# A change to a kernel

A Trainium2 kernel in Tile for eight cores. Each change is traced through the code before it is run; then its result is given, and at the end why.

## The inputs

From the reference program:

~~~python
kernel_name = 'mk_macaron_d1_jaxref_r2_6da5e8'
~~~

The reference program's inputs, by name, type and shape, before any split over the cores:

~~~text
L0_attn_x: bfloat16 [8, 1024, 512]
L0_attn_Wq: bfloat16 [512, 512]
L0_attn_bq: bfloat16 [512]
L0_attn_Wk: bfloat16 [512, 512]
L0_attn_bk: bfloat16 [512]
L0_attn_Wv: bfloat16 [512, 512]
L0_attn_bv: bfloat16 [512]
L0_attn_Wo: bfloat16 [512, 512]
L0_attn_bo: bfloat16 [512]
L0_ffn_w_router: bfloat16 [512, 32]
L0_ffn_w_gate: bfloat16 [32, 512, 512]
L0_ffn_w_up: bfloat16 [32, 512, 512]
L0_ffn_w_down: bfloat16 [32, 512, 512]
~~~

## The kernel

This version passes the check below. Parts that the changes do not touch are left out, as marked.

~~~python
import numpy as np
import concourse.bass as bass
import concourse.tile as tile
from concourse import mybir, replica_groups
from concourse.replica_groups import CoreAddress
F32 = mybir.dt.float32
F16 = mybir.dt.float16
BF16 = mybir.dt.bfloat16
I32 = mybir.dt.int32
U32 = mybir.dt.uint32
ALU = mybir.AluOpType
ACT = mybir.ActivationFunctionType
AX = mybir.AxisListType
GROUPS = [list(range(8))]
T, D, E, C = 8192, 512, 32, 320
MS = 108
CS = 3 * MS
EPS = 1e-5
# ... lines 19 to 25 left out
def _consts():
    p = np.arange(128)
    j = np.arange(8)
    c = np.arange(CS)
    slot = (c % MS) * 3 + c // MS
    slot = np.where(slot < C, slot, -1)
    e = np.arange(E)
    f32 = np.concatenate(
        [
            np.tile(e - 64.0, (128, 1)),
            np.tile((e % 4) * 8 * CS + (e // 4) * CS, (128, 1)),
        ],
# ... lines 38 to 44 stand in the diff
        [
            (p[:, None] < p[None, :]),
            np.ones((128, 128)),
            np.eye(128),
            np.tile(slot, (128, 1)),
            tid1,
            tid2,
            np.tile(e - 64.0, (128, 8)),
# ... lines 53 to 55 left out
    ).astype(np.float16)
    r, a = p[:32] // 4, p[:32] % 4
    s4 = (a[:, None] == np.arange(4)[None, :]).astype(np.float16)
    sel = np.concatenate([s4, s4 * (1024.0 * r[:, None])], 1).astype(np.float16)
    mask = np.repeat((np.arange(8)[None, :] < np.arange(8)[:, None])[:, :, None], 128, 2)
    inv = 1.0 / 10000.0 ** (np.arange(0, 32, 2, dtype=np.float32) / 32)
    fr = np.arange(1024, dtype=np.float32)[None, :] * inv[:, None]
    ang = np.tile(fr, (8, 1))
    rope = np.stack([np.cos(ang), np.sin(ang)], 1).astype(np.float16)
    return f32, f16, sel, mask.astype(np.float16), rope
def kernel(tc, ins, outs):
    nc = tc.nc
    from contextlib import ExitStack
    x_in = ins["L0_attn_x"]
    xflat = x_in.rearrange("b t d -> (b t) d") if hasattr(x_in, "rearrange") else x_in[:, :, :].rearrange("b t d -> (b t) d")
    out = outs[0]
    pid = nc.partition_id()
    cf32, cf16, csel, cmask, crope = _consts()
    import ml_dtypes
    with ExitStack() as st:
# ... lines 76 to 81 stand in the diff
                out=x0[:, 4 * h : 4 * h + 4, :],
                in_=x_in[bass.ds(pid, 1), 512 * h : 512 * h + 512, :].rearrange("b (j p) d -> p (b j) d", p=128),
            )
        kf16 = cp.tile([128, cf16.shape[1]], F16, name="kf16")
        nc.scalar.dma_start(out=kf16[:], in_=nc.inline_tensor(cf16, name="kf16c")[:, :])
        wr = cp.tile([128, 4, E], BF16, name="wr")
        nc.scalar.dma_start(out=wr[:], in_=ins["L0_ffn_w_router"][:, :].rearrange("(k p) e -> p k e", p=128))
        kf32 = cp.tile([128, 64], F32, name="kf32")
        nc.scalar.dma_start(out=kf32[:], in_=nc.inline_tensor(cf32, name="kf32c")[:, :])
        ksel = cp.tile([32, 8], F16, name="ksel")
        nc.scalar.dma_start(out=ksel[:], in_=nc.inline_tensor(csel, name="kselc")[:, :])
        kmask = cp.tile([8, 128], F16, name="kmask")
        nc.sync.dma_start(
            out=kmask[:],
            in_=nc.inline_tensor(cmask, name="kmaskc")[bass.ds(pid, 1), :, :].rearrange("b r p -> (b r) p"),
        )
        U, ones, ident = kf16[:, 0:128], kf16[:, 128:256], kf16[:, 256:384]
        slotc = kf16[:, 384 : 384 + CS]
        tids = [kf16[:, 384 + CS + 256 * i : 384 + CS + 256 * (i + 1)] for i in range(2)]
        o = 384 + CS + 512
        eio = kf16[:, o : o + 256].rearrange("p (j e) -> p j e", e=E)
        perm = kf16[:, o + 256 : o + 384]
        rbase = kf32[:, 32:64].unsqueeze(1).to_broadcast([128, 8, 32])
# ... lines 105 to 158 stand in the diff
                scalar1=-0.5,
                scalar2=1597463007.0,
# ... lines 161 to 173 stand in the diff
                    in0=src(i),
                    scalar1=mv[:rows, i, 0:1],
                    scalar2=y[:rows, i : i + 1],
# ... lines 177 to 182 stand in the diff
                for k in range(4):
                    nc.tensor.transpose(
                        pt[:, k, :rows], src[:rows, i, 128 * k : 128 * k + 128], ident[:rows, :rows]
                    )
                eng = nc.scalar.copy if i % 2 == 0 else nc.vector.tensor_copy
# ... lines 188 to 241 stand in the diff
                for s in range(1, 8):
                    nc.tensor.matmul(
                        prb[:, s * E : 256], lhsT=ones, rhs=OHf[:, : (8 - s) * E], start=False, stop=False
                    )
                nc.tensor.matmul(
                    pr,
                    lhsT=kmask[:],
                    rhs=call[:].unsqueeze(1).to_broadcast([8, 8, E]),
# ... lines 250 to 252 left out
                LT = sp.tile([128, 8, E], F16, name=f"LT{l}")
                nc.vector.tensor_tensor(
                    out=LT[:], in0=OH[:], in1=tids[l].rearrange("p (j e) -> p j e", e=E), op=ALU.mult
                )
                t2 = sp.tile([128, 8, E], F32, name=f"t2{l}")
                nc.vector.tensor_tensor(
                    out=t2[:], in0=pr.rearrange("p (j e) -> p j e", e=E), in1=OH[:], op=ALU.mult
                )
# ... lines 261 to 267 stand in the diff
                    )
                    nc.tensor.matmul(
                        ptab[0:32, 0:CS], lhsT=LT[:, j, :], rhs=OP[:, j, :], start=(j == 0), stop=(j == 7)
                    )
                tab = sp.tile([32, CS], F16, name=f"tab{l}")
                nc.vector.tensor_copy(out=tab[:], in_=ptab[0:32, 0:CS])
                tin = sp.tile([32, CS], F16, name=f"tin{l}")
                with tc.collective(replica_groups=GROUPS, shared_outs=[tin[:]], sems=1) as cc:
                    inc = cc.remote_dma_broadcast_einops(
                        tin[:], tab[:], remote_sem=cc.sems[0], rearrange="R (S a) f -> S (R a) f"
                    )
                    cc.wait_inc(cc.sems[0], inc, acquire=[tin[:]])
                ind = sp.tile([32, CS], F16, name=f"ind{l}")
                nc.vector.tensor_scalar(out=ind[:], in0=tin[:], scalar1=1.0, scalar2=None, op0=ALU.min)
                pib = bank("yp")
                pidx = pib[:, 0:12].rearrange("p (i a) -> p i a", a=4)
                for i in range(3):
                    cols = slice(i * MS, (i + 1) * MS)
                    nc.tensor.matmul(pidx[:MS, i, :], lhsT=tin[:, cols], rhs=ksel[:, 0:4], start=True, stop=False)
                    nc.tensor.matmul(pidx[:MS, i, :], lhsT=ind[:, cols], rhs=ksel[:, 4:8], start=False, stop=True)
                gi = sp.tile([128, 3, 4], I32, name=f"gi{l}")
                nc.vector.tensor_scalar(
                    out=gi[:MS], in0=pidx[:MS], scalar1=-1.0, scalar2=0.0, op0=ALU.add, op1=ALU.max
                )
# ... lines 292 to 304 stand in the diff
                gate = sp.tile([128, 8], F32, name=f"gate{l}")
                nc.vector.tensor_reduce(out=gate[:], in_=L[:], axis=AX.X, op=ALU.add)
                nc.vector.reciprocal(out=gate[:], in_=gate[:])
                acc = sp.tile([128, 8], F32, name=f"acc{l}")
                nc.vector.tensor_scalar(
                    out=acc[:], in0=pos[:], scalar1=float(C), scalar2=0.5, op0=ALU.is_lt, op1=ALU.mult
                )
                nc.vector.tensor_tensor(out=gate[:], in0=gate[:], in1=acc[:], op=ALU.mult)
                nc.vector.tensor_tensor(out=t2[:], in0=OH[:], in1=rbase, op=ALU.mult)
                rowf = sp.tile([128, 8], F32, name=f"rowf{l}")
                nc.vector.tensor_reduce(out=rowf[:], in_=t2[:], axis=AX.X, op=ALU.add)
                posc = sp.tile([128, 8], F32, name=f"posc{l}")
                nc.vector.tensor_scalar(
                    out=posc[:], in0=pos[:], scalar1=float(C - 1), scalar2=None, op0=ALU.min
                )
                nc.vector.tensor_tensor(out=rowf[:], in0=rowf[:], in1=posc[:], op=ALU.add)
                rowi = sp.tile([128, 8], I32, name=f"rowi{l}")
                nc.vector.tensor_copy(out=rowi[:], in_=rowf[:])
                yv = ytab[l][:, :].rearrange("(a r p i) d -> a r p (i d)", a=4, r=8, i=3)
# ... lines 324 to 332 stand in the diff
                    transpose_tiles(pp, xgn, 3, MS, xT, lambda i: MS * i)
                    hT = hp.tile([128, 4, CS], BF16, name="hT")
                    for mf in range(4):
                        gp = bank("gp")
                        up = bank("up")
                        for w, ps in ((wg, gp), (wu, up)):
                            for k in range(4):
                                nc.tensor.matmul(
                                    ps[:, 0:CS],
                                    lhsT=w[:, a, k, 128 * mf : 128 * mf + 128],
                                    rhs=xT[:, k, :],
                                    start=(k == 0),
                                    stop=(k == 3),
                                )
                        sg = hp.tile([128, CS], BF16, name="sg")
                        nc.scalar.activation(out=sg[:], in_=gp[:, 0:CS], func=ACT.Silu)
                        nc.vector.tensor_tensor(out=hT[:, mf, :], in0=up[:, 0:CS], in1=sg[:], op=ALU.mult)
                    yS = hp.tile([128, 3, D], BF16, name="yS")
# ... lines 351 to 357 stand in the diff
                                start=(k == 0),
# ... lines 359 to 371 stand in the diff
                        out=gy[:, j, :],
                        out_offset=None,
                        in_=ytab[l][:, :],
                        in_offset=bass.IndirectOffsetOnAxis(ap=rowi[:, j : j + 1], axis=0),
                    )
                    fin(j, gy, gate)
# ... lines 378 to 421 stand in the diff
                    for k in range(4):
                        nc.tensor.matmul(
                            pm[:],
                            lhsT=wT[n][:, k, 128 * g : 128 * g + 128],
                            rhs=xaT[:, k, cs],
                            start=(k == 0),
                            stop=(k == 3),
                        )
                    q0 = wk.tile([128, 512], F16, name="q0")
                    nc.scalar.activation(
                        out=q0[:], in_=pm[:], func=ACT.Identity, bias=bqkf[:, bi, g : g + 1], scale=1.0
                    )
                    pr = pp.tile([128, 512], F32, name="pr")
                    nc.tensor.matmul(pr[:], lhsT=perm, rhs=q0[:], start=True, stop=True)
                    ta = wk.tile([128, 512], F16, name="ta")
                    tb = wk.tile([128, 512], F16, name="tb")
                    nc.vector.tensor_tensor(out=ta[:], in0=q0[:], in1=cossin[:, 0, cs], op=ALU.mult)
                    nc.vector.tensor_tensor(out=tb[:], in0=pr[:], in1=cossin[:, 1, cs], op=ALU.mult)
                    nc.vector.tensor_tensor(out=dst[:, g, cs], in0=ta[:], in1=tb[:], op=ALU.add)
                for h in range(2):
                    qk("k", kT, 1, 0, h)
                for h in range(2):
                    qk("q", qT, 0, 0, h)
# ... lines 445 to 451 stand in the diff
                            rhs=kT[32 * hd : 32 * hd + 32, 0, 512 * h : 512 * h + 512],
                            start=True,
                            stop=True,
                            tile_position=(32 * hd, 0),
                        )
                        nc.vector.tensor_reduce(
                            out=mx[:, 2 * hd + h : 2 * hd + h + 1], in_=ps[:], axis=AX.X, op=ALU.max
                        )
                m4 = ap_.tile([128, 4], F32, name="m4")
                nc.vector.tensor_reduce(
                    out=m4[:], in_=mx[:].rearrange("p (a b) -> p a b", b=2), axis=AX.X, op=ALU.max
                )
                m1 = ap_.tile([128, 1], F32, name="m1")
# ... lines 465 to 491 stand in the diff
                    qc, g, kp = steps[n]
                    cs = slice(256 * qc, 256 * qc + 256)
                    sl = [pss.tile([128, 2, 2, 256], F32, name="s2") for _ in range(2)]
                    for kk in range(2):
                        kt = 2 * kp + kk
                        for hd in range(4):
                            r0 = 32 * hd
                            nc.tensor.matmul(
                                sl[hd // 2][:, hd % 2, kk, :],
                                lhsT=kT[r0 : r0 + 32, g, 128 * kt : 128 * kt + 128],
                                rhs=qT[r0 : r0 + 32, g, cs],
# ... lines 503 to 507 left out
                    for s in sl:
                        P = pP.tile([128, 2, 2, 256], BF16, name="P")
                        nc.scalar.activation(out=P[:], in_=s[:], func=ACT.Exp, bias=cneg[:, 0:1], scale=sc)
                        P_of[n].append(P)
                def accum(n):
                    qc, g, kp = steps[n]
                    cs = slice(256 * qc, 256 * qc + 256)
                    if kp == 0:
                        av_of[g] = psa.tile([128, 2, 256], F32, name="av")
                    av = av_of[g]
                    P = P_of.pop(n)
                    for w in range(2):
                        for kk in range(2):
                            kt = 2 * kp + kk
                            for hd in range(4):
                                r0 = 32 * hd
                                hc = 128 * g + r0
                                nc.tensor.matmul(
                                    av[r0 : r0 + 32, w, :],
                                    lhsT=v[:, kt, hc : hc + 32] if w == 0 else ones[:, 0:32],
                                    rhs=P[hd // 2][:, hd % 2, kk, :],
                                    start=(w == 0 and kt == 0),
                                    stop=(w == 1 and kt == 7),
# ... lines 531 to 573 stand in the diff
            return halves[h][:]
        node = lambda arm, r: replica_groups.logical_to_physical_core_id(
            arm.logical - arm.logical % 8 + r, arm.node_id_4
        )
        shared = [t[:] for t in lands + halves]
        with tc.collective(replica_groups=GROUPS, shared_outs=shared, sems=2) as cc:
            for arm in tc.SwitchCoreId([mybir.EngineType.Pool], n=128):
                r = arm.logical % 8
                masks = [replica_groups.get_dma_mask_from_physical(node(arm, s), node(arm, 0)) for s in range(8)]
                dst = CoreAddress.from_physical(node(arm, 0))
                if not r:
                    cc.wait_entry_barrier(synchronizes=shared)
                for h in range(2):
                    if r:
                        cc.remote_dma(
                            slot(r, h).rearrange("p j d -> p (j d)"),
                            fo[:, 4 * h : 4 * h + 4, :].rearrange("p j d -> p (j d)"),
                            remote_sem=cc.sems[h],
                            pid=dst.pnc,
                            routing_id=dst.rid,
                            dma_engine_mask=masks[r],
                        )
                    else:
                        cc.wait_inc(
                            cc.sems[h],
                            sum(bin(x).count("1") for x in masks[1:]),
                            acquire=[slot(s, h) for s in range(1, 8)],
                        )
        with tc.If(pid == 0):
            for h in range(2):
                for r in range(8):
                    src = fo[:, 4 * h : 4 * h + 4, :] if r == 0 else slot(r, h)
                    nc.sync.dma_start(
                        out=out[r, 512 * h : 512 * h + 512, :].rearrange("(j p) d -> p j d", p=128), in_=src
                    )
~~~

## The check

Each version is built for the chip and then run in the instruction-level simulator with its race detector on. The run must end, and the outputs must be finite and agree with the reference within bounds. A version can fail by a data race, a semaphore race, a deadlock, NaN or inf, wrong values, a read of memory that it has not written, or a refusal by the build. The simulator fills memory that was never written with NaN and refuses most reads of bytes that still belong to an earlier tile. Tile gives a tile its slot at its first write; tiles of one tag take their slots in the order in which the code first writes them, while other ready work may be reordered; a deadlock over slots is found when the kernel is built. The race detector takes semaphore waits and drains, with what follows from them, as order. Queue order serves between TensorE's matmuls and transposes, except in the row-tile case below; on another engine it does not order a compute instruction's write after an earlier compute instruction's read, whatever the distance. It also counts as data races, when nothing orders them, two engines on one PSUM bank and 32-partition quadrant, reads included; two matmuls from different row tiles of one tiling mode into one bank and quadrant; and two Pool instructions in which different Q7 cores both read or both write the same 16 partitions, the cores being counted from each operand's start partition. A wait on an engine's compute instruction covers its earlier compute instructions. Most reads of SBUF or PSUM bytes last written under another tensor's name are refused, padding included.

## Change 1, to the kernel above

~~~diff
--- before.py
+++ after.py
@@ -38,7 +38,7 @@
         1,
     ).astype(np.float32)
     tid1 = np.repeat(j[None, :] * 128 + p[:, None] + 1, E, axis=1)
-    tid2 = np.repeat(p[:, None] * 8 + j[None, :] + 1, E, axis=1)
+    tid2 = np.repeat((j // 2)[None, :] * 256 + p[:, None] * 2 + (j % 2)[None, :] + 1, E, axis=1)
     perm = np.where((p[None, :] % 32 < 16) & (p[:, None] == p[None, :] + 16), -1.0, 0.0)
     perm = perm + ((p[None, :] % 32 >= 16) & (p[:, None] == p[None, :] - 16))
     f16 = np.concatenate(
@@ -76,6 +76,8 @@
         cp = st.enter_context(tc.tile_pool(name="const", bufs=1))
         wp = st.enter_context(tc.tile_pool(name="wts", bufs=1))
         big = st.enter_context(tc.tile_pool(name="big", bufs=1))
+        xpool = st.enter_context(tc.tile_pool(name="xpool", bufs=1))
+        lnp = st.enter_context(tc.tile_pool(name="lnp", bufs=2))
         x0 = big.tile([128, 8, D], BF16, name="x0")
         for h in range(2):
             nc.sync.dma_start(
@@ -105,54 +107,80 @@
         wg = wp.tile([128, 4, 4, D], BF16, name="wg")
         wu = wp.tile([128, 4, 4, D], BF16, name="wu")
         wd = wp.tile([128, 4, 4, D], BF16, name="wd")
-        for a in range(4):
+        def load_expert(a, w, n):
+            nc.sync.dma_start(
+                out=w[:, a, :, :], in_=ins[f"L0_ffn_w_{n}"][a, :, :].rearrange("(k p) f -> p k f", p=128)
+            )
+        for a in range(2):
             for w, n in ((wg, "gate"), (wu, "up"), (wd, "down")):
+                load_expert(a, w, n)
+        wnat = xpool.tile([128, 4, 4, D], BF16, name="x2")
+        identb = cp.tile([128, 128], BF16, name="identb")
+        bqk = cp.tile([128, 2, 4], BF16, name="bqk")
+        brow = cp.tile([128, 2, D], BF16, name="brow")
+        cossin = cp.tile([128, 2, 1024], F16, name="cossin")
+        bqkf = cp.tile([128, 2, 4], F32, name="bqkf")
+        epst = cp.tile([128, 1], F32, name="epst")
+        nc.vector.memset(epst[:], EPS)
+        wT = {n: wp.tile([128, 4, D], BF16, name=f"wT{n}") for n in ("q", "k", "v", "o")}
+        def late_loads(after):
+            for a in range(2, 4):
+                for w, n in ((wg, "gate"), (wu, "up"), (wd, "down")):
+                    after(w[0:1, a, 0, 0:1])
+                    load_expert(a, w, n)
+            for i, n in enumerate(("q", "k", "v", "o")):
+                after(wnat[0:1, i, 0, 0:1])
                 nc.sync.dma_start(
-                    out=w[:, a, :, :], in_=ins[f"L0_ffn_w_{n}"][a, :, :].rearrange("(k p) f -> p k f", p=128)
-                )
-        wnat = {}
-        natpool = st.enter_context(tc.tile_pool(name="nat", bufs=1))
-        for n in ("q", "k", "v", "o"):
-            wnat[n] = natpool.tile([128, 4, D], BF16, name=f"wn{n}")
-            nc.sync.dma_start(out=wnat[n][:], in_=ins[f"L0_attn_W{n}"][:, :].rearrange("(k p) d -> p k d", p=128))
-        identb = cp.tile([128, 128], BF16, name="identb")
-        nc.sync.dma_start(
-            out=identb[:], in_=nc.inline_tensor(np.eye(128).astype(ml_dtypes.bfloat16), name="identbc")[:, :]
-        )
-        bqk = cp.tile([128, 2, 4], BF16, name="bqk")
-        nc.sync.dma_start(out=bqk[:, 0, :], in_=ins["L0_attn_bq"][:].rearrange("(k p) -> p k", p=128))
-        nc.sync.dma_start(out=bqk[:, 1, :], in_=ins["L0_attn_bk"][:].rearrange("(k p) -> p k", p=128))
-        brow = cp.tile([128, 2, D], BF16, name="brow")
-        nc.sync.dma_start(out=brow[:, 0, :], in_=ins["L0_attn_bv"][:].unsqueeze(0).to_broadcast([128, D]))
-        nc.sync.dma_start(out=brow[:, 1, :], in_=ins["L0_attn_bo"][:].unsqueeze(0).to_broadcast([128, D]))
-        cossin = cp.tile([128, 2, 1024], F16, name="cossin")
-        nc.sync.dma_start(out=cossin[:], in_=nc.inline_tensor(crope, name="ropec")[:, :, :])
-        bqkf = cp.tile([128, 2, 4], F32, name="bqkf")
-        wT = {n: wp.tile([128, 4, D], BF16, name=f"wT{n}") for n in ("q", "k", "v", "o")}
+                    out=wnat[:, i, :, :], in_=ins[f"L0_attn_W{n}"][:, :].rearrange("(k p) d -> p k d", p=128)
+                )
+            after(identb[0:1, 0:1])
+            nc.sync.dma_start(
+                out=identb[:], in_=nc.inline_tensor(np.eye(128).astype(ml_dtypes.bfloat16), name="identbc")[:, :]
+            )
+            after(cossin[0:1, 0, 0:1])
+            nc.sync.dma_start(out=cossin[:], in_=nc.inline_tensor(crope, name="ropec")[:, :, :])
+            after(brow[0:1, 0, 0:1])
+            nc.sync.dma_start(out=brow[:, 0, :], in_=ins["L0_attn_bv"][:].unsqueeze(0).to_broadcast([128, D]))
+            after(brow[0:1, 1, 0:1])
+            nc.sync.dma_start(out=brow[:, 1, :], in_=ins["L0_attn_bo"][:].unsqueeze(0).to_broadcast([128, D]))
+            for i, n in enumerate(("bq", "bk")):
+                after(bqk[0:1, i, 0:1])
+                nc.sync.dma_start(out=bqk[:, i, :], in_=ins[f"L0_attn_{n}"][:].rearrange("(k p) -> p k", p=128))
         def prep_weights(pp):
-            for i, n in enumerate(("q", "k", "v", "o")):
+            for i, n in enumerate(("v", "k", "q", "o")):
                 for kd in range(4):
                     pt = pp.tile([128, D], BF16, name="ptr")
                     for ko in range(4):
                         nc.tensor.transpose(
                             pt[:, 128 * ko : 128 * ko + 128],
-                            wnat[n][:, ko, 128 * kd : 128 * kd + 128],
+                            wnat[:, "qkvo".index(n), ko, 128 * kd : 128 * kd + 128],
                             identb[:],
                         )
                     eng = nc.vector.tensor_copy if kd % 2 else nc.scalar.copy
                     eng(out=wT[n][:, kd, :], in_=pt[:])
             nc.vector.tensor_copy(out=bqkf[:], in_=bqk[:])
-        def layernorm(sp, src, n, rows, dst, tagp):
-            st6 = sp.tile([128, n, 6], F32, name=f"st6{tagp}")
-            mv = sp.tile([128, n, 2], F32, name=f"mv{tagp}")
+        def stats(src, n, rows, tagp):
+            st6 = lnp.tile([128, n, 6], F32, name=f"st6{tagp}")
+            mv = lnp.tile([128, n, 2], F32, name=f"mv{tagp}")
             for i in range(n):
                 nc.vector.bn_stats(out=st6[:rows, i, :], in_=src(i))
             for i in range(n):
                 nc.vector.bn_aggr(out=mv[:rows, i, :], in_=st6[:rows, i, :])
-            v = sp.tile([128, n], F32, name=f"lv{tagp}")
-            y = sp.tile([128, n], F32, name=f"ly{tagp}")
-            t = sp.tile([128, n], F32, name=f"lt{tagp}")
+            return mv
+        def rstd_act(mv, n, rows, tagp):
+            y = lnp.tile([128, n], F32, name=f"ly{tagp}")
+            nc.scalar.activation(out=y[:rows], in_=mv[:rows, :, 1], func=ACT.Sqrt, bias=epst[:rows, 0:1], scale=1.0)
+            nc.vector.reciprocal(out=y[:rows], in_=y[:rows])
+            return y
+        def rstd_dve(mv, n, rows, tagp):
+            v = lnp.tile([128, n], F32, name=f"lv{tagp}")
+            y = lnp.tile([128, n], F32, name=f"ly{tagp}")
+            t = lnp.tile([128, n], F32, name=f"lt{tagp}")
+            w = lnp.tile([128, n], F32, name=f"lw{tagp}")
             nc.vector.tensor_scalar(out=v[:rows], in0=mv[:rows, :, 1], scalar1=EPS, scalar2=None, op0=ALU.add)
+            nc.vector.tensor_scalar(
+                out=w[:rows], in0=mv[:rows, :, 1], scalar1=EPS, scalar2=-0.5, op0=ALU.add, op1=ALU.mult
+            )
             nc.vector.tensor_scalar(
                 out=y[:rows].bitcast(I32),
                 in0=v[:rows].bitcast(I32),
@@ -161,13 +189,14 @@
                 op0=ALU.mult,
                 op1=ALU.add,
             )
-            nc.vector.tensor_scalar(out=v[:rows], in0=v[:rows], scalar1=-0.5, scalar2=None, op0=ALU.mult)
             for _ in range(3):
                 nc.vector.tensor_tensor(out=t[:rows], in0=y[:rows], in1=y[:rows], op=ALU.mult)
-                nc.vector.tensor_tensor(out=t[:rows], in0=t[:rows], in1=v[:rows], op=ALU.mult)
+                nc.vector.tensor_tensor(out=t[:rows], in0=t[:rows], in1=w[:rows], op=ALU.mult)
                 nc.vector.scalar_tensor_tensor(
                     out=y[:rows], in0=t[:rows], scalar=1.5, in1=y[:rows], op0=ALU.add, op1=ALU.mult
                 )
+            return y
+        def norm_dve(src, dst, n, rows, mv, y):
             for i in range(n):
                 nc.vector.tensor_scalar(
                     out=dst(i),
@@ -177,6 +206,19 @@
                     op0=ALU.subtract,
                     op1=ALU.mult,
                 )
+        def norm_act(src, dst, n, rows, mv, y, tagp):
+            nb = lnp.tile([128, n], F32, name=f"nb{tagp}")
+            nc.vector.scalar_tensor_tensor(
+                out=nb[:rows], in0=mv[:rows, :, 0], scalar=-1.0, in1=y[:rows], op0=ALU.mult, op1=ALU.mult
+            )
+            for i in range(n):
+                nc.scalar.activation(
+                    out=dst(i),
+                    in_=src(i),
+                    func=ACT.Identity,
+                    bias=nb[:rows, i : i + 1],
+                    scale=y[:rows, i : i + 1],
+                )
         def transpose_tiles(pp, src, n, rows, dst, col):
             for i in range(n):
                 pt = pp.tile([128, 4, 128], F16, name="ptr")
@@ -188,54 +230,49 @@
                 eng(out=dst[:, :, col(i) : col(i) + rows], in_=pt[:, :, :rows])
         ytab = [nc.dram_tensor(f"ytab{l}", [4 * 8 * CS, D], BF16) for l in range(2)]
         xall = nc.dram_tensor("xall", [T, D], F16)
-        def moe(l, xn, xnT, gather_src, fin, extra):
+        def route_a(l, sp, lg, cnt, flag):
+            m = sp.tile([128, 8], F32, name=f"mx{l}")
+            nc.vector.tensor_reduce(out=m[:], in_=lg, axis=AX.X, op=ALU.max)
+            mb = m[:].unsqueeze(2).to_broadcast([128, 8, E])
+            eq = sp.tile([128, 8, E], F16, name=f"eq{l}")
+            nc.vector.tensor_tensor(out=eq[:], in0=lg, in1=mb, op=ALU.is_equal)
+            t1 = sp.tile([128, 8, E], F16, name=f"t1{l}")
+            nc.vector.tensor_tensor(out=t1[:], in0=eq[:], in1=eio, op=ALU.mult)
+            idx = sp.tile([128, 8], F16, name=f"idx{l}")
+            nc.vector.tensor_reduce(out=idx[:], in_=t1[:], axis=AX.X, op=ALU.min)
+            OH = sp.tile([128, 8, E], F16, name=f"OH{l}")
+            nc.vector.tensor_tensor(
+                out=OH[:], in0=eio, in1=idx[:].unsqueeze(2).to_broadcast([128, 8, E]), op=ALU.is_equal
+            )
+            return m, OH
+        def counts(l, sp, OH, pc):
+            for j in range(8):
+                nc.tensor.matmul(
+                    pc[0:1, 0:E], lhsT=ones[:, 0:1], rhs=OH[:, j, :], start=(j == 0), stop=(j == 7)
+                )
+            cnt = sp.tile([1, E], F16, name=f"cnt{l}")
+            nc.vector.tensor_copy(out=cnt[:], in_=pc[0:1, 0:E])
+            call = sp.tile([8, E], F16, name=f"call{l}")
+            with tc.collective(replica_groups=GROUPS, shared_outs=[call[:]], sems=1) as cc:
+                inc = cc.remote_dma_broadcast_einops(
+                    call[:], cnt[:], remote_sem=cc.sems[0], repeat="R p f -> S (R p) f"
+                )
+                cc.wait_inc(cc.sems[0], inc, acquire=[call[:]])
+            return call
+        def moe(l, logits, gather_src, fin, extra, tail):
             with ExitStack() as ms:
                 sp = ms.enter_context(tc.tile_pool(name=f"m{l}", bufs=1))
                 hp = ms.enter_context(tc.tile_pool(name=f"h{l}", bufs=2))
-                pp = ms.enter_context(tc.tile_pool(name=f"mp{l}", bufs=2, space=bass.MemoryType.PSUM))
+                pp = ms.enter_context(
+                    tc.tile_pool(name=f"mp{l}", bufs=2, space=bass.MemoryType.PSUM, reuse_waits="tile")
+                )
                 def bank(name):
                     return pp.tile([128, 512], F32, name=name)
-                if xnT is None:
-                    xnT = sp.tile([128, 4, 1024], F16, name=f"xnT{l}")
-                    transpose_tiles(pp, xn, 8, 128, xnT, lambda i: 128 * i)
-                lgb = bank("gp")
-                lg = lgb[:, 0:256].rearrange("p (j e) -> p j e", e=E)
-                for j in range(8):
-                    for k in range(4):
-                        nc.tensor.matmul(
-                            lg[:, j, :],
-                            lhsT=xnT[:, k, 128 * j : 128 * j + 128],
-                            rhs=wr[:, k, :],
-                            start=(k == 0),
-                            stop=(k == 3),
-                        )
-                m = sp.tile([128, 8], F32, name=f"mx{l}")
-                nc.vector.tensor_reduce(out=m[:], in_=lg, axis=AX.X, op=ALU.max)
+                lg = logits(sp, pp, bank)
+                m, OH = route_a(l, sp, lg, None, None)
+                call = counts(l, sp, OH, bank("up"))
                 mb = m[:].unsqueeze(2).to_broadcast([128, 8, E])
-                eq = sp.tile([128, 8, E], F16, name=f"eq{l}")
-                nc.vector.tensor_tensor(out=eq[:], in0=lg, in1=mb, op=ALU.is_equal)
-                t1 = sp.tile([128, 8, E], F16, name=f"t1{l}")
-                nc.vector.tensor_tensor(out=t1[:], in0=eq[:], in1=eio, op=ALU.mult)
-                idx = sp.tile([128, 8], F16, name=f"idx{l}")
-                nc.vector.tensor_reduce(out=idx[:], in_=t1[:], axis=AX.X, op=ALU.min)
-                OH = sp.tile([128, 8, E], F16, name=f"OH{l}")
-                nc.vector.tensor_tensor(
-                    out=OH[:], in0=eio, in1=idx[:].unsqueeze(2).to_broadcast([128, 8, E]), op=ALU.is_equal
-                )
                 OHf = OH[:].rearrange("p j e -> p (j e)")
-                pc = bank("up")
-                for j in range(8):
-                    nc.tensor.matmul(
-                        pc[0:1, 0:E], lhsT=ones[:, 0:1], rhs=OH[:, j, :], start=(j == 0), stop=(j == 7)
-                    )
-                cnt = sp.tile([1, E], F16, name=f"cnt{l}")
-                nc.vector.tensor_copy(out=cnt[:], in_=pc[0:1, 0:E])
-                call = sp.tile([8, E], F16, name=f"call{l}")
-                with tc.collective(replica_groups=GROUPS, shared_outs=[call[:]], sems=1) as cc:
-                    inc = cc.remote_dma_broadcast_einops(
-                        call[:], cnt[:], remote_sem=cc.sems[0], repeat="R p f -> S (R p) f"
-                    )
-                    cc.wait_inc(cc.sems[0], inc, acquire=[call[:]])
                 prb = bank("yp")
                 pr = prb[:, 0:256]
                 nc.tensor.matmul(pr, lhsT=U, rhs=OHf, start=True, stop=False)
@@ -261,7 +298,7 @@
                 pos = sp.tile([128, 8], F32, name=f"pos{l}")
                 nc.vector.tensor_reduce(out=pos[:], in_=t2[:], axis=AX.X, op=ALU.add)
                 OP = sp.tile([128, 8, CS], F16, name=f"OP{l}")
-                ptab = bank("gp")
+                ptab = bank("up")
                 for j in range(8):
                     nc.vector.tensor_scalar(
                         out=OP[:, j, :], in0=slotc, scalar1=pos[:, j : j + 1], scalar2=None, op0=ALU.is_equal
@@ -292,13 +329,14 @@
                 xg = sp.tile([128, 12, D], gather_src.dtype, name=f"xg{l}")
                 for a in range(4):
                     for i in range(3):
-                        nc.gpsimd.indirect_dma_start(
+                        last = nc.gpsimd.indirect_dma_start(
                             out=xg[:MS, 3 * a + i, :],
                             out_offset=None,
                             in_=gather_src,
                             in_offset=bass.IndirectOffsetOnAxis(ap=gi[:MS, i, a : a + 1], axis=0),
                         )
-                extra(pp)
+                with tc.issue_after(last.ins):
+                    extra(pp, xg)
                 L = sp.tile([128, 8, E], F32, name=f"L{l}")
                 nc.vector.tensor_tensor(out=L[:], in0=lg, in1=mb, op=ALU.subtract)
                 nc.scalar.activation(out=L[:], in_=L[:], func=ACT.Exp)
@@ -324,9 +362,11 @@
                 for a in range(4):
                     if l == 0:
                         xgn = hp.tile([128, 3, D], F16, name="xgn")
-                        layernorm(
-                            hp, lambda i: xg[:MS, 3 * a + i, :], 3, MS, lambda i: xgn[:MS, i, :], "g"
-                        )
+                        src = lambda i: xg[:MS, 3 * a + i, :]
+                        dst = lambda i: xgn[:MS, i, :]
+                        mv = stats(src, 3, MS, "g")
+                        y = rstd_dve(mv, 3, MS, "g")
+                        norm_dve(src, dst, 3, MS, mv, y)
                     else:
                         xgn = xg[:, 3 * a : 3 * a + 3, :]
                     xT = hp.tile([128, 4, CS], F16, name="xT")
@@ -351,7 +391,7 @@
                     for i in range(3):
                         yp = bank("yp")
                         for k in range(4):
-                            nc.tensor.matmul(
+                            lastmm = nc.tensor.matmul(
                                 yp[:MS],
                                 lhsT=hT[:, k, i * MS : (i + 1) * MS],
                                 rhs=wd[:, a, k, :],
@@ -359,13 +399,15 @@
                                 stop=(k == 3),
                             )
                         eng = nc.vector.tensor_copy if i % 2 else nc.scalar.copy
-                        eng(out=yS[:MS, i, :], in_=yp[:MS])
+                        lastev = eng(out=yS[:MS, i, :], in_=yp[:MS])
                     ysrc = yS[:MS].rearrange("p i d -> p (i d)")
                     with tc.collective(replica_groups=GROUPS, shared_outs=[yv[a]], sems=1) as cc:
                         inc = cc.remote_dma_broadcast_einops(
                             yv[a], ysrc, remote_sem=cc.sems[0], repeat="R p f -> S R p f"
                         )
                         cc.wait_inc(cc.sems[0], inc, acquire=[yv[a]])
+                with tc.issue_after(lastmm.ins), tc.issue_after(lastev.ins):
+                    tail(pp)
                 gy = sp.tile([128, 8, D], BF16, name=f"gy{l}")
                 for j in range(8):
                     nc.gpsimd.indirect_dma_start(
@@ -378,44 +420,81 @@
         x1 = big.tile([128, 8, D], F32, name="x1")
         xn = big.tile([128, 8, D], F16, name="xn")
         xa = big.tile([128, 8, D], F16, name="xa")
-        with tc.tile_pool(name="ln0", bufs=1) as sp:
+        def logits0(sp, pp, bank):
             for h in range(2):
-                layernorm(sp, lambda i: x0[:, 4 * h + i, :], 4, 128, lambda i: xn[:, 4 * h + i, :], f"a{h}")
-        def fin_add(dst):
-            def fin(j, gy, gate):
-                nc.vector.scalar_tensor_tensor(
-                    out=dst[:, j, :],
-                    in0=gy[:, j, :],
-                    scalar=gate[:, j : j + 1],
-                    in1=x1[:, j, :],
-                    op0=ALU.mult,
-                    op1=ALU.add,
-                )
-            return fin
-        xh = big.tile([128, 8, D], F16, name="xh")
-        def extra1(pp):
-            nc.scalar.mul(out=xh[:].rearrange("p j d -> p (j d)"), in_=xn[:].rearrange("p j d -> p (j d)"), mul=0.5)
+                src = lambda i: x0[:, 4 * h + i, :]
+                dst = lambda i: xn[:, 4 * h + i, :]
+                mv = stats(src, 4, 128, f"a{h}")
+                y = rstd_act(mv, 4, 128, f"a{h}")
+                if h == 0:
+                    norm_act(src, dst, 4, 128, mv, y, "a")
+                else:
+                    norm_dve(src, dst, 4, 128, mv, y)
+            xnT = sp.tile([128, 4, 1024], F16, name="xnT")
+            lg = bank("gp")[:, 0:256].rearrange("p (j e) -> p j e", e=E)
+            transpose_tiles(pp, xn, 8, 128, xnT, lambda i: 128 * i)
             for j in range(8):
-                nc.gpsimd.tensor_tensor(out=x1[:, j, :], in0=xh[:, j, :], in1=x0[:, j, :], op=ALU.add)
+                for k in range(4):
+                    nc.tensor.matmul(
+                        lg[:, j, :],
+                        lhsT=xnT[:, k, 128 * j : 128 * j + 128],
+                        rhs=wr[:, k, :],
+                        start=(k == 0),
+                        stop=(k == 3),
+                    )
+            return lg
+        def add_half_norm(dst, src):
+            for j in range(8):
+                xh = lnp.tile([128, D], F16, name="xh")
+                nc.scalar.mul(out=xh[:], in_=xn[:, j, :], mul=0.5)
+                nc.gpsimd.tensor_tensor(out=dst[:, j, :], in0=xh[:], in1=src[:, j, :], op=ALU.add)
+        def extra0(pp, xg):
+            add_half_norm(x1, x0)
+            late_loads(lambda ap: nc.vector.tensor_copy(out=ap, in_=xg[0:1, 4, 0:1]))
+        def tail0(pp):
             prep_weights(pp)
-        moe(0, xn, None, xflat, fin_add(x1), extra1)
+            dummy = lnp.tile([128, 1], F32, name="dummy")
+            nc.scalar.activation(out=dummy[:], in_=epst[:], func=ACT.Sqrt)
+        def fin0(j, gy, gate):
+            nc.vector.scalar_tensor_tensor(
+                out=x1[:, j, :],
+                in0=gy[:, j, :],
+                scalar=gate[:, j : j + 1],
+                in1=x1[:, j, :],
+                op0=ALU.mult,
+                op1=ALU.add,
+            )
+            src = lambda i: x1[:, j, :]
+            mv = stats(src, 1, 128, "b")
+            y = rstd_act(mv, 1, 128, "b")
+            norm_act(src, lambda i: xa[:, j, :], 1, 128, mv, y, "b")
+        moe(0, logits0, xflat, fin0, extra0, tail0)
         PEO = {mybir.EngineType.PE, mybir.EngineType.Activation}
         sc = 1.0 / float(np.sqrt(32.0))
+        x2 = xpool.tile([128, 8, D], F32, name="x2")
+        lgS = big.tile([128, 8, E], F32, name="lgS")
         with ExitStack() as as_:
-            ap_ = as_.enter_context(tc.tile_pool(name="att", bufs=1))
-            wk = as_.enter_context(tc.tile_pool(name="attw", bufs=3))
-            for h in range(4):
-                layernorm(ap_, lambda i: x1[:, 2 * h + i, :], 2, 128, lambda i: xa[:, 2 * h + i, :], f"b{h}")
-            for j in range(8):
-                nc.gpsimd.tensor_tensor(out=x1[:, j, :], in0=x1[:, j, :], in1=brow[:, 1, :], op=ALU.add)
+            ap_ = as_.enter_context(tc.tile_pool(name="att", bufs=1, reuse_waits="tile"))
+            wk = as_.enter_context(tc.tile_pool(name="attw", bufs=3, reuse_waits="tile"))
             xaT = ap_.tile([128, 4, 1024], F16, name="xaT")
             qT = ap_.tile([128, 4, 1024], F16, name="qT")
             kT = ap_.tile([128, 4, 1024], F16, name="kT")
             v = ap_.tile([128, 8, D], F16, name="v")
             oT = ap_.tile([128, 4, 1024], F16, name="oT")
             cneg = ap_.tile([128, 1], F32, name="cneg")
-            with tc.tile_pool(name="pq1", bufs=2, space=bass.MemoryType.PSUM) as pp:
-                transpose_tiles(pp, xa, 8, 128, xaT, lambda i: 128 * i)
+            with tc.tile_pool(name="pq1", bufs=2, space=bass.MemoryType.PSUM, reuse_waits="tile") as pp:
+                for j in range(8):
+                    transpose_tiles(pp, xa[:, j : j + 1, :], 1, 128, xaT, lambda i: 128 * j)
+                    pm = pp.tile([128, 512], F32, name="pm")
+                    for k in range(4):
+                        nc.tensor.matmul(
+                            pm[:],
+                            lhsT=xaT[:, k, 128 * j : 128 * j + 128],
+                            rhs=wT["v"][:, k, :],
+                            start=(k == 0),
+                            stop=(k == 3),
+                        )
+                    nc.vector.tensor_tensor(out=v[:, j, :], in0=pm[:], in1=brow[:, 0, :], op=ALU.add)
                 def qk(n, dst, bi, g, h):
                     cs = slice(512 * h, 512 * h + 512)
                     pm = pp.tile([128, 512], F32, name="pm")
@@ -445,7 +524,7 @@
                 mx = ap_.tile([128, 8], F32, name="mx")
                 for hd in range(4):
                     for h in range(2):
-                        ps = pp.tile([128, 512], F32, name="pm")
+                        ps = pp.tile([128, 512], F32, name="smp")
                         nc.tensor.matmul(
                             ps[:],
                             lhsT=qT[32 * hd : 32 * hd + 32, 0, 0:1024:8],
@@ -465,27 +544,69 @@
                 nc.vector.tensor_reduce(out=m1[:], in_=m4[:], axis=AX.X, op=ALU.add)
                 m1h = ap_.tile([128, 1], F16, name="m1h")
                 nc.vector.tensor_scalar(out=m1h[:], in0=m1[:], scalar1=-sc / 512.0, scalar2=None, op0=ALU.mult)
-                pcn = pp.tile([128, 512], F32, name="pr")
+                pcn = pp.tile([128, 512], F32, name="smp")
                 nc.tensor.matmul(pcn[:, 0:1], lhsT=ones, rhs=m1h[:], start=True, stop=True)
                 nc.vector.tensor_copy(out=cneg[:], in_=pcn[:, 0:1])
-                for j in range(8):
-                    pm = pp.tile([128, 512], F32, name="pm")
-                    for k in range(4):
-                        nc.tensor.matmul(
-                            pm[:],
-                            lhsT=xaT[:, k, 128 * j : 128 * j + 128],
-                            rhs=wT["v"][:, k, :],
-                            start=(k == 0),
-                            stop=(k == 3),
-                        )
-                    nc.vector.tensor_tensor(out=v[:, j, :], in0=pm[:], in1=brow[:, 0, :], op=ALU.add)
                 for g in range(1, 4):
                     for n, dst, bi in (("k", kT, 1), ("q", qT, 0)):
                         for h in range(2):
                             qk(n, dst, bi, g, h)
-            with tc.tile_pool(name="ps1", bufs=3, space=bass.MemoryType.PSUM) as pss, tc.tile_pool(
-                name="ps2", bufs=2, space=bass.MemoryType.PSUM
-            ) as psa, tc.tile_pool(name="pP", bufs=6) as pP:
+                for j in range(8):
+                    nc.gpsimd.tensor_tensor(out=x1[:, j, :], in0=x1[:, j, :], in1=brow[:, 1, :], op=ALU.add)
+            xnT2 = ap_.tile([128, 4, 256], F16, name="xnT2")
+            smax = ap_.tile([128, 16], F32, name="smax")
+            smin = ap_.tile([128, 16], F32, name="smin")
+            def token_tail(psm, qc):
+                js = (2 * qc, 2 * qc + 1)
+                for j in js:
+                    po = psm.tile([128, D], F32, name="misc")
+                    for g in range(4):
+                        nc.tensor.matmul(
+                            po[:],
+                            lhsT=oT[:, g, 128 * j : 128 * j + 128],
+                            rhs=wT["o"][:, g, :],
+                            start=(g == 0),
+                            stop=(g == 3),
+                        )
+                        yield
+                    nc.vector.tensor_tensor(out=x2[:, j, :], in0=x1[:, j, :], in1=po[:], op=ALU.add)
+                src = lambda i: x2[:, js[i], :]
+                mv = stats(src, 2, 128, "c")
+                y = rstd_dve(mv, 2, 128, "c")
+                norm_dve(src, lambda i: xn[:, js[i], :], 2, 128, mv, y)
+                with tc.collective(replica_groups=GROUPS, shared_outs=[xav[qc]], sems=1) as cc:
+                    inc = cc.remote_dma_broadcast_einops(
+                        xav[qc],
+                        xn[:, js[0] : js[1] + 1, :].rearrange("p j d -> p (j d)"),
+                        remote_sem=cc.sems[0],
+                        repeat="R p f -> S R p f",
+                    )
+                    cc.wait_inc(cc.sems[0], inc, acquire=[xav[qc]])
+                for _ in range(3):
+                    yield
+                for i, j in enumerate(js):
+                    pt = psm.tile([128, 4, 128], F16, name="misc")
+                    for k in range(4):
+                        nc.tensor.transpose(pt[:, k, :], xn[:, j, 128 * k : 128 * k + 128], ident)
+                    nc.vector.tensor_copy(out=xnT2[:, :, 128 * i : 128 * i + 128], in_=pt[:])
+                    yield
+                yield
+                pl = psm.tile([128, 2, E], F32, name="misc")
+                for i, j in enumerate(js):
+                    for k in range(4):
+                        nc.tensor.matmul(
+                            pl[:, i, :],
+                            lhsT=xnT2[:, k, 128 * i : 128 * i + 128],
+                            rhs=wr[:, k, :],
+                            start=(k == 0),
+                            stop=(k == 3),
+                        )
+                nc.vector.tensor_copy(out=lgS[:, js[0] : js[1] + 1, :], in_=pl[:])
+                yield
+            xav = xall[:, :].rearrange("(r q p j) d -> q r p (j d)", r=8, q=4, p=128)
+            with tc.tile_pool(name="ps1", bufs=3, space=bass.MemoryType.PSUM, reuse_waits="tile") as pss, tc.tile_pool(
+                name="ps2", bufs=1, space=bass.MemoryType.PSUM, reuse_waits="tile"
+            ) as psa, tc.tile_pool(name="pP", bufs=6, reuse_waits="tile") as pP:
                 steps = [(qc, g, kp) for qc in range(4) for g in range(4) for kp in range(4)]
                 P_of, av_of = {}, {}
                 def scores(n):
@@ -531,43 +652,53 @@
                                     tile_position=(0, r0),
                                 )
                     if kp == 3:
+                        avs = wk.tile([128, 2, 256], F32, name="avs")
+                        nc.vector.tensor_copy(out=avs[:], in_=av[:])
                         rc = wk.tile([128, 256], F32, name="rc")
-                        nc.vector.reciprocal(out=rc[:], in_=av[:, 1, :])
-                        nc.vector.tensor_tensor(out=oT[:, g, cs], in0=av[:, 0, :], in1=rc[:], op=ALU.mult)
+                        nc.vector.reciprocal(out=rc[:], in_=avs[:, 1, :])
+                        nc.vector.tensor_tensor(out=oT[:, g, cs], in0=avs[:, 0, :], in1=rc[:], op=ALU.mult)
+                        u = 4 * qc + g
+                        nc.vector.tensor_reduce(
+                            out=smax[:, u : u + 1], in_=avs[:, 1, :], axis=AX.X, op=ALU.max
+                        )
+                        nc.vector.tensor_reduce(
+                            out=smin[:, u : u + 1], in_=avs[:, 1, :], axis=AX.X, op=ALU.min
+                        )
                 with tc.manual_schedule(engines=PEO):
+                    filler, wait = iter(()), 0
                     scores(0)
                     for n in range(len(steps)):
                         if n + 1 < len(steps):
                             scores(n + 1)
                         accum(n)
-            with tc.tile_pool(name="po", bufs=3, space=bass.MemoryType.PSUM) as pp:
-                for h in range(2):
-                    for j in range(4 * h, 4 * h + 4):
-                        po = pp.tile([128, D], F32, name="po")
-                        for g in range(4):
-                            nc.tensor.matmul(
-                                po[:],
-                                lhsT=oT[:, g, 128 * j : 128 * j + 128],
-                                rhs=wT["o"][:, g, :],
-                                start=(g == 0),
-                                stop=(g == 3),
-                            )
-                        nc.vector.tensor_tensor(out=x1[:, j, :], in0=x1[:, j, :], in1=po[:], op=ALU.add)
-                    layernorm(ap_, lambda i: x1[:, 4 * h + i, :], 4, 128, lambda i: xn[:, 4 * h + i, :], f"c{h}")
-        def extra2(pp):
-            nc.scalar.mul(out=xh[:].rearrange("p j d -> p (j d)"), in_=xn[:].rearrange("p j d -> p (j d)"), mul=0.5)
-            for j in range(8):
-                nc.gpsimd.tensor_tensor(out=x1[:, j, :], in0=xh[:, j, :], in1=x1[:, j, :], op=ALU.add)
-        xav = xall[:, :].rearrange("(r p j) d -> r p (j d)", r=8, p=128)
-        with tc.collective(replica_groups=GROUPS, shared_outs=[xav], sems=1) as cc:
-            inc = cc.remote_dma_broadcast_einops(
-                xav, xn[:].rearrange("p j d -> p (j d)"), remote_sem=cc.sems[0], repeat="R p f -> S R p f"
-            )
-            cc.wait_inc(cc.sems[0], inc, acquire=[xav])
+                        if wait:
+                            wait -= 1
+                        else:
+                            next(filler, None)
+                        if n % 16 == 15:
+                            filler, wait = token_tail(psa, n // 16), 2
+                    for _ in filler:
+                        pass
         fo = big.tile([128, 8, D], BF16, name="x0")
-        moe(1, xn, None, xall[:, :], fin_add(fo), extra2)
+        def fin1(j, gy, gate):
+            nc.vector.scalar_tensor_tensor(
+                out=fo[:, j, :],
+                in0=gy[:, j, :],
+                scalar=gate[:, j : j + 1],
+                in1=x2[:, j, :],
+                op0=ALU.mult,
+                op1=ALU.add,
+            )
+        moe(
+            1,
+            lambda sp, pp, bank: lgS[:],
+            xall[:, :],
+            fin1,
+            lambda pp, xg: add_half_norm(x2, x2),
+            lambda pp: None,
+        )
         lands = [wp.tile([128, 2, 8, D], BF16, name=n) for n in ("wg", "wu", "wd")]
-        halves = [natpool.tile([128, 4, D], BF16, name=f"wn{n}") for n in ("q", "k")]
+        halves = [wp.tile([128, 4, D], BF16, name=f"wT{n}") for n in ("q", "k")]
         def slot(r, h):
             if r < 7:
                 return lands[(r - 1) // 2][:, (r - 1) % 2, 4 * h : 4 * h + 4, :]
~~~

### Trace

1. Diff, hunk by hunk.
 - `tid2`: token ids for layer 1.
 - Pools `xpool` (bufs=1) and `lnp` (bufs=2).
 - Weights: experts 0 and 1 load early; `late_loads` holds the rest behind one-element copies. `wnat` becomes one tile with tag `x2`.
 - `layernorm` is split into `stats`, `rstd_act`, `rstd_dve`, `norm_dve` and `norm_act`.
 - `moe`: routing becomes `route_a` and `counts`; logits come from a callback; `ptab` moves from `gp` to `up`; `issue_after` surrounds `extra` and `tail`.
 - `fin0` normalises x1 into `xa` per j; x2 and `lgS` are new tiles.
 - Attention: V moves to the front, a tag `smp` appears, `ps2` drops to bufs=1, and the generator `token_tail` does the output projection, norm, broadcast and layer 1 logits.
 - Step loop: `avs`, `smax`, `smin`, and the pacing of the generator by `filler` and `wait`.
 - The end: `fo` from x2, and `halves` on tags `wTq` and `wTk`.

2. `tid2`. `xav` views rows as `(r q p j)` with q=4, p=128, hence j=2, so a row is 1024r + 256q + 2p + j. `tid2` gives 256(j//2) + 2p + (j%2) + 1. For j=5, p=3 this is 512+6+1+1=520, and row 519 is q=2, p=3, j=1. The largest value is 1024, exact in F16. The maps agree.

3. Tag `x2`. `wnat` is 4·4·512·2 = 16384 bytes and x2 is 8·512·4 = 16384 bytes, one slot. The last reads of `wnat` are the transposes in `prep_weights`, called by `tail0` inside layer 0. x2's first write is in `token_tail`, whose operands come from `wT` made by those transposes. No cycle over the slot appears.

4. `late_loads`. Can the marker copy land after the DMA it precedes? Both write, for example, `w[0:1, a, 0, 0:1]`, a write-after-write that Tile orders with a semaphore. Its source `xg[0:1, 4, 0:1]` is row 0 of the gather a=1, i=1, which writes `xg[:MS, 4, :]`. Written before read.

5. PSUM. `moe`: tags gp, up, yp, ptr, two banks each, 8. `pq1`: ptr, pm, pr, smp, two each, 8. Attention: `s2` is 2·2·256·4 = 4096 bytes, two banks, times 3 is 6; `av` is 2048 bytes and `misc` one bank, at bufs=1, so 8. In layer 0 `lg` keeps one `gp` slot until `L` is computed, and the other is free; `ptab` in `up` follows `pc`, which `cnt` has read. These close.

6. Layer norm. `norm_act` uses scale y and bias −mean·y, which gives (x−mean)·y. `rstd_dve` forms w = −0.5·(var+EPS) from `mv`, leaving `v` intact for the bit estimate. Each `scalar_tensor_tensor` has SBUF inputs starting at partition 0. Values match the old form.

7. `issue_after(last.ins)`: Pool adds queue behind the last gather, which does not depend on them. `tail` follows `lastmm` on TensorE and `lastev` on ScalarE (i=2 is even, so `nc.scalar.copy`). Neither earlier instruction needs anything from the later ones, so no cycle results.

8. `token_tail`: count its yields. The projection loop yields inside `for g in range(4)` for two j: 8. `for _ in range(3)` adds 3, making 11. The transpose loop yields once per j, making 13. The bare `yield` after that loop is the 14th. Only then come `pl = psm.tile(...)`, its eight matmuls and `nc.vector.tensor_copy(out=lgS[:, js[0] : js[1] + 1, :], in_=pl[:])`, followed by yield 15. The `lgS` copy therefore needs a fifteenth `next`.

9. Pacing, by hand. `steps` has 4·4·4 = 64 entries, 16 per qc. At n=15, `filler, wait = token_tail(psa, 0), 2` runs after that trip's `next`. At n=16 `wait` is 2, becomes 1, no `next`. At n=17 it becomes 0, no `next`. At n=18 comes the first `next`. Trips 18 to 31 inclusive give 14 calls. On trip 31 the fourteenth call happens, and then `if n % 16 == 15` replaces `filler` with `token_tail(psa, 1)`.

10. Does anything drain the old generator? After call 14 it stands at the bare `yield`, with `pl` not begun. The only drain is `for _ in filler: pass`, after the whole loop, and it sees just the current generator. The replaced one is dropped with the rest of its body unrun. The same happens at n=47 (calls 34 to 47, 14) for qc=1 and at n=63 (calls 50 to 63, 14) for qc=2. The generator set at n=63 for qc=3 is drained completely. So `lgS[:, 6:8, :]` is written, and `lgS[:, 0:6, :]` never is.

11. Is there another writer of `lgS`? It is allocated by `lgS = big.tile([128, 8, E], F32, name="lgS")`; the printed lines contain no memset and one copy. Its name first appears in this diff, and its logits callback is `lambda sp, pp, bank: lgS[:]`, which computes nothing. The old code computed all eight j within `moe`; that block now exists only in `logits0`. Nothing supplies j 0 to 5.

12. Who reads them? Layer 1's `route_a` begins with `nc.vector.tensor_reduce(out=m[:], in_=lg, axis=AX.X, op=ALU.max)` over all [128, 8, 32]. Columns j=0..5, or 6·32·4 = 768 bytes per partition, were never written under this tile. The simulator's fill there is NaN, or the bytes belong to an earlier tile. Either way the read is of unwritten data, on every schedule, since the omission is in Python tracing.

13. Do the other generator products survive truncation? x2, `xn`, the collective on `xav[qc]` and the transposes all precede yield 14, so they run for each qc. `xnT2` for qc 0 to 2 is written and simply unread. No wait is left unpaired: each `cc.wait_inc` is traced with its broadcast.

14. Remaining places. `avs` copies `av` out before the reciprocal, releasing the single bank by DVE alone; DVE needs no later TensorE work for that copy, so bufs=1 does not lock. `smax` and `smin` are written and not read. `halves` on `wTq`/`wTk` have the same 4·512·2 bytes as those weights, last read in attention. `add_half_norm(x2, x2)` is an elementwise in-place add with equal patterns.

15. Weighing. The riskier-looking orders (tag `x2`, one-bank `av`, `issue_after`) close by data dependences. The generator's last segment is certain to be missing for three of four chunks, and its first consumer is layer 1's max reduction. A NaN further on would only be a consequence of that read. The forecast is a failure by a read of never-written `lgS` columns.

Verdict before the run: it reads memory that it has not written, or goes out of bounds (chance of passing: 4 in 100).

### Result

The version read memory that it had not written, or went out of bounds.

~~~text
concourse.bass_interp.WorkerFailure: Worker process crashed during simulation: 1 (exit code 1), 2 (exit code 1), 3 (exit code 1), 4 (exit code 1), 5 (exit code 1), 6 (exit code 1), 7 (exit code 1), 8 (exit code 1)
Worker 1 raised RuntimeError: Attempt to read data for sbuf tensor lgS_1177 (id: 158) accessed memory that's partially uninitialized
(The other workers' errors are in this exception's `raised`, and on stderr.)
~~~

## Trying a fix

Steps 8 to 12 found this fault. The refused tensor `lgS_1177`, partially uninitialized on worker 1, is the `lgS` whose columns 0 to 5 they show unwritten; all eight workers crashed. The repair resumes each generator past its fourteenth yield before `filler` is replaced, so it drains there.

~~~diff
--- before.py
+++ after.py
@@ -677,4 +677,6 @@
                             next(filler, None)
                         if n % 16 == 15:
+                            for _ in filler:
+                                pass
                             filler, wait = token_tail(psa, n // 16), 2
                     for _ in filler:
~~~

At n=31, 47 and 63 the drain runs the missing segment, so four chunks of two j write all 8 slices of `lgS`; at n=15 it is empty. `pl` needs only the finished `xnT2` copies and the one `misc` bank, freed by VectorE, so no cycle is added and space is unchanged. Layer 1 now runs for the first time, so a race or wrong value hidden there remains the main risk. Chance of passing: 83 in 100.

The patched version passed the check.

The pass confirms that draining each generator before its replacement cures the fault; the patched version was not run on a chip. Its lines name no semaphore, but it gives up spacing for chunks 0 to 2. The thirteenth call emits the second transpose one trip before `pl`, and that trip's step still lies between them; the bare `yield` no longer adds another. Setting `wait` to 1 would by count also do. The forecast's "needs only" is too narrow: `pl` also reads `rhs=wr[:, k, :]`.

## Why change 1 failed

The deciding rule is the code's: statements behind a yield that is not resumed emit nothing, so the program built for the engines lacks them. Before the change `moe` computed the logits of all eight j in a plain loop ahead of the routing, so no pacing could drop any.

A chip is harmed too: its program would lack those writes and would route six token groups on leftover bytes.

The trace in hindsight. The forecast was right. Steps 8 to 10 decided it, and recounted they hold, as do columns 0 to 5 and 6·32·4 = 768 bytes in step 12. The result settles that `lgS` is partly unwritten when read; it does not name the reading instruction. The code bears out step 12's choice of the `tensor_reduce`: each other reader of `lg` in layer 1 also takes `m`, which that reduction writes. The patch leaves alone the `x2` tag, the single `av` buffer and `issue_after`, which steps 3, 7 and 14 had closed, and the patched version passed with them.

To carry over. When instructions are emitted from a Python generator paced by a loop, count its yields up to the last needed write against the `next` calls made before it is replaced: the calls must exceed the yields ahead of that write. Draining it before the replacement makes the set of emitted instructions independent of that count, though not their places in the order.
